# Attention, four-direction selective scan, offset blur and gated attention over eight images

A Trainium2 kernel in raw Bass, and a series of changes to it. Each change is traced through the code, then its result is given.

The kernel runs hand-written instruction streams for the sync, tensor, scalar, GpSimd and vector engines, ordered by semaphores. One image's attention comes first; a `Fori` loop then interleaves the attention of image `img + 1` with the scans of image `img`, in the order that `schedule` lists, and runs the later layers of image `img`; the last image's scans and later layers close the program. Matmul results go to the eight banks of `ps`, from which the scalar and vector engines evacuate them into SBUF, mostly into regions of the shared tensor `R_`. `Signal.at` turns an image and a count into a threshold, and SP raises each such semaphore by 1 at the start. Constants are loaded once by DMAs that count on `c_in`.

## The inputs

The reference program's inputs, by name, type and shape:

~~~text
x: float32 [8, 384, 32, 32]
L0_conv_qkvo_w: float32 [1536, 384, 1, 1]
L0_conv_qkvo_b: float32 [1536]
L0_conv_lepe_w: float32 [384, 1, 5, 5]
L0_conv_lepe_b: float32 [384]
L0_conv_proj_w: float32 [384, 384, 1, 1]
L0_conv_proj_b: float32 [384]
L1_conv_x_proj_weight: float32 [4, 44, 384]
L1_conv_dt_projs_weight: float32 [4, 384, 12]
L1_conv_dt_projs_bias: float32 [4, 384]
L1_conv_A_logs: float32 [1536, 16]
L1_conv_Ds: float32 [1536]
L1_conv_ln_weight: float32 [384]
L1_conv_ln_bias: float32 [384]
L2_conv_offset: float32 [48, 2]
L3_conv_wq: float32 [192, 384]
L3_conv_bq: float32 [192]
L3_conv_wk: float32 [192, 384]
L3_conv_bk: float32 [192]
L3_conv_wv: float32 [384, 384]
L3_conv_bv: float32 [384]
L3_conv_w_proj: float32 [384, 384]
L3_conv_b_proj: float32 [384]
L3_conv_bn_gamma: float32 [384]
L3_conv_bn_beta: float32 [384]
L3_conv_bn_mean: float32 [384]
L3_conv_bn_var: float32 [384]
L3_conv_w_se1: float32 [96, 384]
L3_conv_b_se1: float32 [96]
L3_conv_w_se2: float32 [384, 96]
L3_conv_b_se2: float32 [384]
~~~

## The kernel

This version passes the check below. Parts that the changes do not touch are left out, as marked.

~~~python
import numpy as np
import concourse.bass as bass
from concourse import mybir
from contextlib import ExitStack
F32 = mybir.dt.float32
ACT = mybir.ActivationFunctionType
ALU = mybir.AluOpType
AX = mybir.AxisListType
B, C, HH, WW = 8, 384, 32, 32
L = HH * WW
P = 128
NC = C // P
LB = L // P
HALF = 512
HEADS, HD = 12, 32
SC0 = HD ** -0.5
GH = 4
GROUPS0 = HEADS // GH
SB = 2 * LB
TB = 2 * LB * (GH // 2)
K, R, N = 4, 12, 16
XR = R + 2 * N
GN_ = 4
SLOTS = 5
STEPS1 = K * NC * N
HELD = 5
LAG = 2
POS, CPP = 48, 8
PG = POS // 4
QK3 = 192
QC3 = QK3 // 2
SE = C // 4
SC3 = 32.0 ** -0.5
GROUPS = 32
EPS = 1e-5
VEC = {n: i for i, n in enumerate(
    ["bq", "bk", "bv", "bo", "lepe_b", "proj_b", "D0", "D1", "D2", "D3", "ln_w", "ln_b",
     "dtb0", "dtb1", "dtb2", "dtb3", "bv3", "bproj3", "gamma", "beta", "mean", "var", "bse2"])}
NV = len(VEC)
DIRS = [(1, 0), (1, 1), (0, 0), (0, 1)]
def schedule(attention, scans):
    before = {}
    def put(u, *ev):
        before.setdefault(u, []).append(ev)
    per = STEPS1 // K
    for run in range(STEPS1 // GN_):
        u = GN_ * run + GN_ + LAG
        put(u, "y", run)
        if run >= 2 * per // GN_ - NC and run < 2 * per // GN_:
            put(u, "m", run - (2 * per // GN_ - NC))
    for k in range(1, K):
        for hf in range(2):
            put(per * k - 22 + 3 * hf, "x", k, hf)
        for c in range(NC):
            u = per * k - 6 + GN_ * c
            put(u, "d", k, 2 * c)
            put(u + 1, "d", k, 2 * c + 1)
            put(u + 2, "l", k, c)
            put(u + 4, "t", k, c)
    whole = STEPS1 // GROUPS0
    first = whole // 4
    for g in range(GROUPS0):
        u0 = whole * g
        for n in range(SB):
            put(u0 + n * first // SB, "S", SB * g + n)
            put(u0 + n * first // SB, "R", SB * g + n)
        put(u0 + first, "N", g)
        for j in range(TB):
            u = u0 + first + j * (whole - first) // TB
            put(u, "T", TB * g + j)
            put(u, "E", TB * g + j)
            if j:
                put(u, "V", TB * g + j - 1)
                if j == TB // 2:
                    put(u, "O", 2 * g)
        put(u0 + whole, "V", TB * g + TB - 1)
        put(u0 + whole, "O", 2 * g + 1)
    order = [("x", 0, hf) for hf in range(2)]
    for c in range(NC):
        order += [("d", 0, 2 * c), ("d", 0, 2 * c + 1)]
    for c in range(NC):
        order += [("l", 0, c), ("t", 0, c)]
    for u in range(STEPS1 + LAG + 1):
        evs = before.get(u, [])
        order += [ev for ev in evs if ev[0] in "VO"] + [ev for ev in evs if ev[0] not in "VO"]
        if u < STEPS1 + LAG:
            order.append(("s", u))
    return [ev for ev in order if (attention if ev[0] in "SRNTEVO" else scans)]
def bursts_so_far(order):
    seen, out = dict.fromkeys("STxd", 0), []
    for ev in order:
        out.append(dict(seen))
        if ev[0] in seen:
            seen[ev[0]] += 1
    return out
def place(i):
    k, u = i // (STEPS1 // K), i % (STEPS1 // K)
    return i, k, u // GN_ % NC, GN_ * (u // (NC * GN_)) + u % GN_
def slot_used(i):
    k, n = i // N, i % N
    return STEPS1 // K * k + NC * GN_ * (n // GN_) + (NC - 1) * GN_ + n % GN_ + 1
class Signal:
    def __init__(self, handle, per):
        self.h, self.per = handle, per
    def at(self, img, n):
        return img * self.per + (n + 1)
def build(nc, t):
    ctx = ExitStack()
    with ctx:
        def sb(name, cols, parts=P):
            return ctx.enter_context(nc.sbuf_tensor(name, [parts, cols], F32))
        signals = []
        def sem(name, per):
            s = Signal(ctx.enter_context(nc.semaphore(name)), per)
            if per:
                signals.append(s)
            return s
# ... lines 118 to 131 left out
        X = sb("X", NC * L)
        R_ = sb("R", 47 * 1024)
        gn0_t = sb("gn0_t", 40)
        ps = ctx.enter_context(nc.psum_tensor("ps", [P, 8, HALF], F32))
        ga = group_avg[:, :].rearrange("p (a b m) -> p a b m", a=NC, b=NC)
        X3 = X[:, :].rearrange("p (c l) -> p c l", c=NC)
        def reg(at, words):
            return R_[:, at:at + words]
        def vec(name, c):
            i = VEC[name] * NC + c
            return vecs[:, i:i + 1]
        def banks(b):
            return ps[:, b:b + 2, :].rearrange("p b n -> p (b n)")
        K1 = 1024
        def chunks(at):
            return reg(at, NC * L).rearrange("p (c l) -> p c l", c=NC)
        def blocks(at):
            return reg(at, NC * L).rearrange("p (b c) -> p b c", b=LB)
        def weights(at, cols):
            return reg(at, NC * cols).rearrange("p (c o) -> p c o", c=NC)
# ... lines 152 to 157 left out
        mx = sb("mx", 2 * GH * LB)
        own = sb("own_block", LB)
        xn0 = chunks(16 * K1)
        xa0 = chunks(19 * K1)
# ... lines 162 to 195 left out
        at3 += NC * (2 * QK3 + 2 * C + SE)
        wse2 = R_[0:SE, at3:at3 + C]
        mx4 = mx[:, :].rearrange("p (r b f) -> p r b f", r=GH, b=LB)
        qb = derived[:, 0:3]
# ... lines 200 to 203 left out
        tmp_d = derived[:, 14:20]
        c_in = sem("consts_loaded", 0)
        pre_v = sem("pre_vector", 0)
        pre_a = sem("pre_scalar", 0)
# ... lines 208 to 232 left out
        qk_ps = sem("qk_projected", 6)
        qk_sb = sem("qk_evacuated", 6)
        vt_ps = sem("vT_projected", LB)
        vt_sb = sem("vT_evacuated", LB)
# ... lines 237 to 286 left out
        x3 = sem("x3_ready", 1)
        p3_ps = sem("qk3_in_psum", 4)
        p3_sb = sem("qk3_evacuated", 4)
        v3_ps = sem("vT3_in_psum", LB)
        v3_sb = sem("vT3_evacuated", LB)
        s3_ps = sem("scores3_ready", LB)
        s3_mx = sem("rowmax3_ready", LB)
        s3_ex = sem("probs3_ready", LB)
        s3_nm = sem("probs3_normalized", LB)
        s3_tp = sem("probs3T_in_psum", LB)
        s3_ts = sem("probs3T_ready", LB)
        y3_ps = sem("y3_in_psum", 2 * NC)
        y3_sb = sem("y3_evacuated", 2 * NC)
        se_pool = sem("pooled_ready", 1)
        se_h = sem("se_hidden_in_psum", 1)
        se_hr = sem("se_hidden_ready", 1)
        se_z = sem("se_logits_in_psum", 1)
        se_zb = sem("se_logits_ready", 1)
        se_e = sem("se_exp_ready", 1)
        se_w = sem("gated_weights_ready", 1)
        f_ps = sem("proj3_in_psum", NC)
        f_sb = sem("out_ready", NC)
        out_st = sem("out_stored", 16)
        bc_d = t["bc_scratch"]
        sx_d = t["shift_scratch"]
        s2_d = t["rows_scratch"]
        o2_d = t["blur_scratch"]
        block = ctx.enter_context(nc.Block())
        def img3(a, img):
            return a[img].rearrange("(c p) l -> p c l", p=P)
        def transposed(ap):
            return ap.rearrange("p (h w) -> p w h", w=WW)
        @block.sync
        def _(sp):
            for s in signals:
                sp.sem_inc(s.h, 1)
            for name, dst in [("ident", ident[:, :]), ("group_avg", group_avg[:, :]), ("vecs", vecs[:, :]),
                              ("vec96", vec96[0:QC3, :]), ("lepe_w", lepe_w[:, :]), ("A_logs", negA[:, :]),
                              ("w_xproj", w_xproj[:, :]),
                              ("row_index", R_[:, 0:1]), ("col_row", R_[:, 32:64]), ("own_block", own[:, :])]:
                sp.dma_start(dst, t[name]).then_inc(c_in.h, 16)
            with nc.allow_non_contiguous_dma(reason="48 offsets, once"):
                for q in range(4):
                    src = t["offset"][q * PG:(q + 1) * PG, :].rearrange("g d -> (g d)")
                    sp.dma_start(R_[32 * q:32 * q + 32, 64:64 + 2 * PG],
                                 src[None, :].to_broadcast([32, 2 * PG])).then_inc(c_in.h, 16)
                src = t["offset"].rearrange("g d -> (g d)")
                sp.dma_start(R_[:, 96:96 + 2 * POS], src[None, :].to_broadcast([P, 2 * POS])).then_inc(c_in.h, 16)
            sp.wait_ge(pre_v.h, 2)
            sp.dma_start(sx_d, shifts).then_inc(pre_st.h, 16)
            sp.wait_ge(pre_st.h, 16)
            def before_attention(img):
                sp.dma_start(xa0, img3(t["x"], img)).then_inc(xa_in.h, 16)
                sp.dma_start(w0a, t["w_qkvo"][:, :, 0:3 * C]).then_inc(wa_in.h, 16)
            def scans(img):
                for k in range(K):
                    at = 64 * (k % 2)
                    sp.wait_ge(dt_ps.h, dt_ps.at(img, 2 * NC * max(k - 1, 0)))
                    sp.dma_start(w_dt[at + 32:at + 32 + R, :], t["w_dt"][:, k * C:(k + 1) * C]).then_inc(wd_in.h, 16)
                    sp.wait_ge(xd_sb.h, xd_sb.at(img, 2 * k + 2))
                    sp.dma_start(bc_d[k, 0:N], xdbl[at:at + N, :]).then_inc(bc_st.h, 16)
                    if k:
                        sp.wait_ge(hc_sb.h, hc_sb.at(img, slot_used(k * N - SLOTS)))
                    sp.dma_start(bc_d[k, N:], xdbl[at + N:at + 2 * N, :]).then_inc(bc_st.h, 16)
                    sp.wait_ge(bc_st.h, bc_st.at(img, 32 * (k + 1)))
                    for n in range(N):
                        i = k * N + n
                        if i >= SLOTS and n:
                            sp.wait_ge(hc_sb.h, hc_sb.at(img, slot_used(i - SLOTS)))
                        rows = bc_d[k].rearrange("(t n) l -> n t l", t=2)[n]
                        sp.dma_start(bc[i % SLOTS], rows[None, :, :].to_broadcast([P, 2, L])).then_inc(bc_ld[i % SLOTS].h, 16)
            def after_scans(img):
                sp.wait_ge(y_ps.h, y_ps.at(img, STEPS1))
                sp.dma_start(shifts, sx_d).then_inc(ws_in.h, 16)
                for name, dst in [("wq3", wq3), ("wk3", wk3), ("wv3", wv3), ("wp3", wp3), ("wse1", wse1), ("wse2", wse2)]:
                    sp.dma_start(dst, t[name]).then_inc(w3_in.h, 16)
                sp.wait_ge(gn_out.h, gn_out.at(img, 2))
                sp.dma_start(s2_d.rearrange("(c p) l -> p c l", p=P), xn2).then_inc(s2_st.h, 16)
                sp.wait_ge(s2_st.h, s2_st.at(img, 16))
# ... lines 366 to 374 left out
            def store_out(img):
                sp.wait_ge(f_sb.h, f_sb.at(img, NC))
                sp.dma_start(img3(t["out"], img), X3).then_inc(out_st.h, 16)
# ... lines 378 to 381 left out
            def load_residual(img):
                sp.dma_start(X3, img3(t["x"], img)).then_inc(xr_in.h, 16)
# ... lines 384 to 402 left out
        def _(pe):
# ... lines 404 to 410 left out
            def group_mean_of(img, g):
                pe.wait_ge(gn_stat.h, gn_stat.at(img, g + 1))
                group_mean(gn_t[:, 0:3], 0).then_inc(gn_mean.h, 1)
            def group_var_of(img, g):
                pe.wait_ge(gn_dev.h, gn_dev.at(img, g + 1))
                group_mean(gn_t[:, 16:19], 8).then_inc(gn_var.h, 1)
            def group_norm(img, g):
                group_mean_of(img, g)
                group_var_of(img, g)
            def project(dst, lhs, rhs, parts=P):
                for hf in range(2):
                    for c in range(NC):
                        mm = pe.matmul(dst[0:parts, hf * HALF:(hf + 1) * HALF], lhs[:, c], rhs(c, hf),
                                       start=c == 0, stop=c == NC - 1)
                return mm
            def rows_of(x):
                return lambda c, hf: x[:, c, hf * HALF:(hf + 1) * HALF]
# ... lines 428 to 432 left out
            def before_attention(img, norm=None):
                pe.wait_ge(g0_stat.h, g0_stat.at(img, 1))
                group_mean(gn0_t[:, 0:3], 0).then_inc(g0_mean.h, 1)
                pe.wait_ge(g0_dev.h, g0_dev.at(img, 1))
                group_mean(gn0_t[:, 16:19], 8).then_inc(g0_var.h, 1)
                pe.wait_ge(g0_out.h, g0_out.at(img, 1))
                pe.wait_ge(wa_in.h, wa_in.at(img, 16))
                for i in range(6):
                    if i >= 2:
                        pe.wait_ge(qk_sb.h, qk_sb.at(img, i - 1))
                    project(banks(2 * (i % 2)), w0a[:, :, i * P:(i + 1) * P], rows_of(xa0)).then_inc(qk_ps.h, 1)
                    if i == 3 and norm is not None:
                        group_mean_of(norm, 0)
                    if i == 4 and norm is not None:
                        group_var_of(norm, 0)
                for b in range(LB):
                    if b >= 2:
                        pe.wait_ge(vt_sb.h, vt_sb.at(img, b - 1))
                    for c in range(NC):
                        mm = pe.matmul(ps[:, 4 + b % 2, 0:C], xa0[:, c, b * P:(b + 1) * P], w0a[:, c, 2 * C:3 * C],
                                       start=c == 0, stop=c == NC - 1)
                    mm.then_inc(vt_ps.h, 1)
            def attention(img, kind, a, so_far, scans=0):
                if kind == "S":
                    g, qc, hf = a // SB, a % SB // 2, a % 2
                    if a == 0:
                        pe.wait_ge(qk_sb.h, qk_sb.at(img, 6))
                        pe.wait_ge(vt_sb.h, vt_sb.at(img, LB))
                    bank = 0 if scans else 4 * (a % 2)
# ... lines 462 to 500 left out
                                  q4[row:row + HD, g, qh * HALF:(qh + 1) * HALF], start=True, stop=False)
                    for j in range(2):
                        row = HD * (2 * pair + j)
                        mm = pe.matmul(ps[:, bank + j, :], ones[row:row + LB, :],
                                       maxrow[row:row + LB, 4 * qh:4 * qh + 4, :], start=False, stop=True)
                    mm.then_inc(t_ps.h, 1)
                if kind == "V":
                    g, qh, kb, pair = a // TB, a % TB // (2 * LB), a % (2 * LB) // 2, a % 2
                    if kb == 0 and pair == 0 and a:
                        pe.wait_ge(o_sb.h, o_sb.at(img, 2 * g + qh))
                    pe.wait_ge(t_exp.h, t_exp.at(img, a + 1))
                    for j in range(2):
                        row = HD * (2 * pair + j)
                        pe.matmul(ps[row:row + HD, 2, :], vT[:, kb, P * g + row:P * g + row + HD], pT[a % 2][:, j, :],
                                  start=kb == 0, stop=kb == LB - 1)
                    for j in range(2):
                        row = HD * (2 * pair + j)
                        mm = pe.matmul(ps[row:row + HD, 3, :], ones[:, 0:HD], pT[a % 2][:, j, :],
                                       start=kb == 0, stop=kb == LB - 1)
                    mm.then_inc(pv_ps.h, 1)
            def turn_v(img, m):
                if m:
                    pe.wait_ge(lv_sb.h, lv_sb.at(img, m))
                turn_blocks(4, lambda b: vT[:, b, m * P:(m + 1) * P]).then_inc(lv_ps.h, 1)
            def after_attention(img):
                pe.wait_ge(g0_again.h, g0_again.at(img, 1))
                pe.wait_ge(wb_in.h, wb_in.at(img, 32))
                pe.wait_ge(o_sb.h, o_sb.at(img, 2 * GROUPS0))
                for m in range(NC):
                    if m == 2:
                        pe.wait_ge(vo_sb.h, vo_sb.at(img, 1))
                    project(banks(2 * (m % 2)), wo0[:, :, m * P:(m + 1) * P], rows_of(xn0)).then_inc(vo_ps.h, 1)
                pe.wait_ge(r_sb.h, r_sb.at(img, NC))
                for m in range(NC):
                    if m == 2:
                        pe.wait_ge(x1.h, x1.at(img, 1))
                    project(banks(2 * (m % 2)), wp0[:, :, m * P:(m + 1) * P], rows_of(res)).then_inc(p0_ps.h, 1)
            wx = w_xproj[:, :].rearrange("p (c k r) -> p c k r", c=NC, k=K)
            def bank0_free(img, so_far, attention):
                if attention:
                    pe.wait_ge(qk_sb.h, qk_sb.at(img, 6))
                if attention and so_far["S"]:
                    pe.wait_ge(s_max.h, s_max.at(img, so_far["S"]))
                if attention and so_far["T"]:
                    pe.wait_ge(t_exp.h, t_exp.at(img, so_far["T"]))
            def scan(img, kind, k, u=0, so_far=None, attention=0):
                if kind in "xdlt":
                    cols, back = DIRS[k]
                if kind in "sym":
                    u = k
                if kind == "m":
                    c = u
                    pe.wait_ge(y_sb.h, y_sb.at(img, STEPS1 // 2 // GN_ - NC + c + 1))
                    turn_blocks(4, lambda b: ysum[:, b, c * P:(c + 1) * P]).then_inc(mg_ps.h, 1)
                    pe.wait_ge(mg_sb.h, mg_sb.at(img, c + 1))
                    turn_blocks(4, lambda b: turned[:, b * P:(b + 1) * P]).then_inc(mg_tp.h, 1)
                if kind == "x":
                    if k == 0 and u == 0:
                        pe.wait_ge(gn_out.h, gn_out.at(img, 1))
                    if u:
                        pe.wait_ge(xd_sb.h, xd_sb.at(img, 2 * k + 1))
                    elif k:
                        pe.wait_ge(dt_abs.h, dt_abs.at(img, 2 * NC * k))
                    bank0_free(img + 1, so_far, attention)
                    for c in range(NC):
                        rhs = U[:, c, :]
                        rhs = transposed(rhs)[:, u * 16:u * 16 + 16, :] if cols else rhs[:, u * HALF:(u + 1) * HALF]
                        mm = pe.matmul(ps[0:XR, 0, :], wx[:, c, cols + 2 * back, :], rhs, start=c == 0, stop=c == NC - 1)
                    mm.then_inc(xd_ps.h, 1)
                if kind == "d":
                    c, hf = u // 2, u % 2
                    at = 64 * (k % 2) + 32
                    if u == 0:
                        pe.wait_ge(xd_sb.h, xd_sb.at(img, 2 * k + 2))
                        pe.wait_ge(wd_in.h, wd_in.at(img, 16 * (k + 1)))
                    else:
                        pe.wait_ge(dt_abs.h, dt_abs.at(img, 2 * NC * k + u))
                    bank0_free(img + 1, so_far, attention)
                    pe.matmul(ps[:, 0, :], w_dt[at:at + R, c * P:(c + 1) * P], xdbl[at:at + R, hf * HALF:(hf + 1) * HALF],
                              start=True, stop=True).then_inc(dt_ps.h, 1)
# ... lines 581 to 667 left out
                def turn3(u):
                    pe.wait_ge(s3_nm.h, s3_nm.at(img, u + 1))
                    if u:
                        pe.wait_ge(s3_ts.h, s3_ts.at(img, u))
                    for b in range(LB):
                        mm = pe.matmul(ps[:, 4 + b // 4, (b % 4) * P:(b % 4 + 1) * P],
                                       prob3[u % 2][:, b * P:(b + 1) * P], ident[:, :],
                                       start=True, stop=True, is_transpose=True)
                    mm.then_inc(s3_tp.h, 1)
                def values3(hf):
                    pe.wait_ge(s3_ts.h, s3_ts.at(img, 4 * hf + 4))
                    for m in range(NC):
                        i = hf * NC + m
                        if i >= 2:
                            pe.wait_ge(y3_sb.h, y3_sb.at(img, i - 1))
                        for b in range(LB):
                            mm = pe.matmul(ps[:, 6 + i % 2, :], vT3[:, b, m * P:(m + 1) * P], prT3[hf][:, b, :],
                                           start=b == 0, stop=b == LB - 1)
                        mm.then_inc(y3_ps.h, 1)
                for u in range(LB + 1):
                    if u < LB:
                        scores3(u)
                    if u >= 1:
                        turn3(u - 1)
                    if u == 5:
                        values3(0)
                values3(1)
                pe.wait_ge(se_pool.h, se_pool.at(img, 1))
                for c in range(NC):
                    mm = pe.matmul(ps[0:SE, 0, 0:1], wse1[:, c, :], se_t[:, 8 + c:9 + c], start=c == 0, stop=c == NC - 1)
                mm.then_inc(se_h.h, 1)
                pe.wait_ge(se_hr.h, se_hr.at(img, 1))
                for c in range(NC):
                    mm = pe.matmul(ps[:, 1, c:c + 1], wse2[:, c * P:(c + 1) * P], se_t[0:SE, 12:13], start=True, stop=True)
                mm.then_inc(se_z.h, 1)
                pe.wait_ge(se_w.h, se_w.at(img, 1))
                pe.wait_ge(y3_sb.h, y3_sb.at(img, 2 * NC))
                for m in range(NC):
                    if m == 2:
                        pe.wait_ge(f_sb.h, f_sb.at(img, 1))
                    project(banks(2 * (m % 2)), wg3[:, :, m * P:(m + 1) * P], rows_of(y3)).then_inc(f_ps.h, 1)
            pe.wait_ge(c_in.h, 16 * 15)
            before_attention(0)
            order = schedule(True, False)
            for ev, so_far in zip(order, bursts_so_far(order)):
                attention(0, *ev, so_far)
            for m in range(NC):
                turn_v(0, m)
            after_attention(0)
            with pe.Fori(0, B - 1) as img:
                before_attention(img + 1, norm=img)
                order = schedule(True, True)
                for ev, so_far in zip(order, bursts_so_far(order)):
                    if ev[0] in "SRNTEVO":
                        attention(img + 1, *ev, so_far, scans=1)
                    else:
                        scan(img, *ev, so_far=so_far, attention=1)
                layers_1_to_3(img)
                after_attention(img + 1)
            group_norm(B - 1, 0)
            for ev in schedule(False, True):
                scan(B - 1, *ev)
            layers_1_to_3(B - 1, ahead=False)
        @block.scalar
        def _(act):
            act.wait_ge(c_in.h, 16 * 15)
            act.activation(negA[:, :], negA[:, :], ACT.Exp).then_inc(pre_a.h, 1)
            act.wait_ge(pre_v.h, 1)
            for which, n in enumerate((PG, POS)):
                at = 1024 + which * 8192
                for lo, wide in [(at, n * 32)] + [(at + 2048 + 64 * j, n) for j in range(5)]:
                    act.activation(R_[:, lo:lo + wide], R_[:, lo:lo + wide], ACT.Exp, scale=-2.0).then_inc(pre_a.h, 1)
            act.wait_ge(pre_v.h, 3)
            def before_attention(img):
                for i in range(6):
                    act.wait_ge(qk_ps.h, qk_ps.at(img, i + 1))
                    if i < 3:
                        act.activation(q4[:, i, :], banks(2 * (i % 2)), ACT.Identity, bias=qb[:, i:i + 1], scale=SC0)\
                            .then_inc(qk_sb.h, 1)
                    else:
                        act.activation(k4[:, i - 3, :], banks(2 * (i % 2)), ACT.Identity, bias=vec("bk", i - 3))\
                            .then_inc(qk_sb.h, 1)
            def attention(img, kind, a, scans=0):
                if kind == "E":
                    bank = 0 if scans else 4 * (a % 2)
                    act.wait_ge(t_ps.h, t_ps.at(img, a + 1))
                    if a >= 2:
                        act.wait_ge(pv_ps.h, pv_ps.at(img, a - 1))
                    act.activation(pT[a % 2].rearrange("p j q -> p (j q)"), banks(bank), ACT.Exp).then_inc(t_exp.h, 1)
            def pad_v(img, m):
                act.wait_ge(lv_ps.h, lv_ps.at(img, m + 1))
                if m:
                    act.wait_ge(lp_sb.h, lp_sb.at(img, m))
                inner = vpad.rearrange("p (h w) -> p h w", w=36)[:, 2:34, 2:34]
                act.activation(inner, banks(4).rearrange("p (h w) -> p h w", w=WW), ACT.Identity, bias=vec("bv", m))\
                    .then_inc(lv_sb.h, 1)
            def after_attention(img):
                for m in range(NC):
                    act.wait_ge(vo_ps.h, vo_ps.at(img, m + 1))
                    if m == 2:
                        act.wait_ge(r_sb.h, r_sb.at(img, 1))
                    act.activation(gate0[m % 2], banks(2 * (m % 2)), ACT.Identity, bias=vec("bo", m)).then_inc(vo_sb.h, 1)
            def scan(img, kind, k, u=0):
                if kind in "xdlt":
                    cols, back = DIRS[k]
# ... lines 773 to 807 left out
            def layers_1_to_3(img, ahead=True):
                for c in range(NC):
                    act.wait_ge(lt_ps.h, lt_ps.at(img, c + 1))
                    if c == 2:
                        act.wait_ge(x2.h, x2.at(img, 1))
                    act.activation(gel[c % 2], banks(2 * (c % 2)), ACT.Gelu, bias=vec("ln_b", c), scale=vec("ln_w", c))\
                        .then_inc(g_sb.h, 1)
                if ahead:
                    pad_v(img + 1, 0)
                for r in range(6):
                    act.wait_ge(m2_ps.h, m2_ps.at(img, r + 1))
                    act.activation(mid2[:, 4 * r:4 * r + 4, :].rearrange("p a m -> p (a m)"), ps[:, r % 2, :], ACT.Copy)\
                        .then_inc(m2_sb.h, 1)
                if ahead:
                    pad_v(img + 1, 1)
                    pad_v(img + 1, 2)
                for i in range(4):
                    act.wait_ge(p3_ps.h, p3_ps.at(img, i + 1))
                    if i < 2:
                        act.activation(q3[0:QC3, i, :], banks(2 * (i % 2))[0:QC3, :], ACT.Identity,
                                       bias=qb3[0:QC3, i:i + 1], scale=SC3).then_inc(p3_sb.h, 1)
                    else:
                        act.activation(k3[0:QC3, i - 2, :], banks(2 * (i % 2))[0:QC3, :], ACT.Identity,
                                       bias=vec96[0:QC3, i:i + 1]).then_inc(p3_sb.h, 1)
                def exps3(u):
                    act.wait_ge(s3_mx.h, s3_mx.at(img, u + 1))
                    if u >= 2:
                        act.wait_ge(s3_tp.h, s3_tp.at(img, u - 1))
                    act.activation(prob3[u % 2], banks(2 * (u % 2)), ACT.Exp, bias=se_t[:, 16 + u:17 + u],
                                   accum_out=se_t[:, 24 + u:25 + u]).then_inc(s3_ex.h, 1)
                def turned3(u):
                    act.wait_ge(s3_tp.h, s3_tp.at(img, u + 1))
                    hf, j = u // 4, u % 4
                    act.activation(prT3[hf][:, :, j * P:(j + 1) * P], banks(4).rearrange("p (b q) -> p b q", b=LB),
                                   ACT.Copy).then_inc(s3_ts.h, 1)
                def values3(hf):
                    for m in range(NC):
                        i = hf * NC + m
                        act.wait_ge(y3_ps.h, y3_ps.at(img, i + 1))
                        act.activation(y3[:, m, hf * HALF:(hf + 1) * HALF], ps[:, 6 + i % 2, :], ACT.Identity,
                                       bias=vec("bv3", m), accum_out=se_t[:, i:i + 1]).then_inc(y3_sb.h, 1)
                for u in range(LB + 1):
                    if u < LB:
                        exps3(u)
                    if u >= 1:
                        turned3(u - 1)
                    if u == 5:
                        values3(0)
                values3(1)
                act.wait_ge(se_zb.h, se_zb.at(img, 1))
                act.activation(se_t[:, 36:39], se_t[:, 33:36], ACT.Exp, scale=-1.0).then_inc(se_e.h, 1)
            before_attention(0)
            for ev in schedule(True, False):
                attention(0, *ev)
            for m in range(NC):
                pad_v(0, m)
            after_attention(0)
            with act.Fori(0, B - 1) as img:
                before_attention(img + 1)
                for ev in schedule(True, True):
                    if ev[0] in "SRNTEVO":
                        attention(img + 1, *ev, scans=1)
                    else:
                        scan(img, *ev)
# ... lines 872 to 877 left out
        def _(pool):
            pool.memset(half_neg[:, :], -0.5).then_inc(pre_g.h, 1)
            pool.wait_ge(pre_g.h, 1)
            pool.wait_ge(pre_v.h, 3)
            pool.tensor_tensor(inv3, tmp_d[:, 0:3], half_neg[:, 0:3], ALU.pow).then_inc(pre_g.h, 1)
            def before_attention(img):
                pool.wait_ge(g0_eps.h, g0_eps.at(img, 1))
                pool.tensor_tensor(gn0_t[:, 32:35], gn0_t[:, 24:27], half_neg[:, 0:3], ALU.pow).then_inc(g0_rstd.h, 1)
            def group_norm(img, g):
                pool.wait_ge(gn_eps.h, gn_eps.at(img, g + 1))
                pool.tensor_tensor(gn_t[:, 32:35], gn_t[:, 24:27], half_neg[:, 0:3], ALU.pow).then_inc(gn_rstd.h, 1)
            def scan(img, kind, k, u=0):
                if kind in "xdlt":
                    cols, back = DIRS[k]
                if kind in "sym":
                    u = k
                if kind == "t":
                    c = u
                    pool.wait_ge(dt_sum.h, dt_sum.at(img, k * NC + c + 1))
                    u_in, d_in, d_out = U[:, c, :], dt[:, c, :], dtu[:, c, :]
                    if cols:
                        u_in = transposed(u_in)
                        d_in, d_out = (a.rearrange("p (w h) -> p w h", h=HH) for a in (d_in, d_out))
                    pool.tensor_tensor(d_out, d_in, u_in, ALU.mult).then_inc(dt_sb.h, 1)
                if kind == "s" and u < STEPS1:
                    i, k, c, n = place(u)
                    pool.wait_ge(h_sb.h, h_sb.at(img, i + 1))
                    pool.tensor_tensor(state[i % HELD], state[i % HELD], bc[(k * N + n) % SLOTS][:, 1, :], ALU.mult)\
                        .then_inc(hc_sb.h, 1)
            def layers_1_to_3(img, ahead=True):
                pool.wait_ge(ln_st.h, ln_st.at(img, 1))
                pool.tensor_tensor(ln_t[:, 16:24], ln_t[:, 24:32], half_neg[:, 0:8], ALU.pow).then_inc(ln_r.h, 1)
                group_norm(img, 1)
                group_norm(img, 2)
            before_attention(0)
            with pool.Fori(0, B - 1) as img:
                before_attention(img + 1)
                group_norm(img, 0)
                for ev in schedule(False, True):
                    scan(img, *ev)
                layers_1_to_3(img)
            group_norm(B - 1, 0)
            for ev in schedule(False, True):
                scan(B - 1, *ev)
            layers_1_to_3(B - 1, ahead=False)
        @block.vector
        def _(v):
            v.wait_ge(c_in.h, 16 * 15)
            v.memset(shifts, 0.0)
            sidx, yrow = R_[:, 0:1], R_[:, 32:64]
            kinds = []
            for which, (n, off) in enumerate(((PG, R_[:, 64:64 + 2 * PG].rearrange("p (g d) -> p g d", d=2)[:, :, 1]),
                                              (POS, R_[:, 96:96 + 2 * POS].rearrange("p (g d) -> p g d", d=2)[:, :, 0]))):
                at = 1024 + which * 8192
                expo = R_[:, at:at + n * 32].rearrange("p (g y) -> p g y", y=32)
                band = R_[:, at + 4096:at + 4096 + n * 32].rearrange("p (g y) -> p g y", y=32)
                taps = [R_[:, at + 2048 + 64 * j:at + 2048 + 64 * j + n] for j in range(5)]
                rnd, sub, moved, keep, tot = (R_[:, at + 3072 + 64 * j:at + 3072 + 64 * j + n] for j in range(5))
                MAGIC = 12582912.0
                v.tensor_scalar(rnd, off, MAGIC, None, ALU.add)
                v.drain()
                v.tensor_scalar(rnd, rnd, MAGIC, None, ALU.subtract)
                v.drain()
                v.tensor_tensor(sub, off, rnd, ALU.subtract)
                v.drain()
                v.tensor_scalar(sub, sub, 0.5, -0.5, ALU.min, ALU.max)
                v.tensor_scalar(moved, rnd, sidx, None, ALU.add)
                v.drain()
                v.tensor_scalar(keep, moved, 0.0, None, ALU.is_ge)
                v.tensor_scalar(tot, moved, 31.0, None, ALU.is_le)
                v.drain()
                v.tensor_tensor(keep, keep, tot, ALU.mult)
                v.tensor_tensor(band, moved[:, :, None].to_broadcast([P, n, 32]),
                                yrow[:, None, :].to_broadcast([P, n, 32]), ALU.subtract)
                v.drain()
                v.tensor_tensor(expo, band, sub[:, :, None].to_broadcast([P, n, 32]), ALU.add)
                v.drain()
                v.tensor_tensor(expo, expo, expo, ALU.mult)
                v.tensor_tensor(band, band, band, ALU.mult)
                v.drain()
                v.tensor_scalar(band, band, 4.5, None, ALU.is_le)
                for j in range(5):
                    v.tensor_scalar(taps[j], sub, float(j - 2), None, ALU.add)
                v.drain()
                for j in range(5):
                    ins = v.tensor_tensor(taps[j], taps[j], taps[j], ALU.mult)
                kinds.append((n, expo, band, taps, keep, tot))
            ins.then_inc(pre_v.h, 1)
            v.wait_ge(pre_a.h, 1 + 2 * 6)
            for which, (n, expo, band, taps, keep, tot) in enumerate(kinds):
# ... lines 968 to 986 left out
            def vec3(name):
                return vecs[:, VEC[name] * NC:VEC[name] * NC + NC]
# ... lines 989 to 1033 left out
            def before_attention(img, norm=None):
                v.wait_ge(xa_in.h, xa_in.at(img, 16))
                channel_stats(xa0, gn0_t).then_inc(g0_stat.h, 1)
                v.wait_ge(g0_mean.h, g0_mean.at(img, 1))
                deviation(gn0_t).then_inc(g0_dev.h, 1)
                v.wait_ge(g0_var.h, g0_var.at(img, 1))
                v.tensor_scalar(gn0_t[:, 24:27], ps[:, 7, 8:11], EPS, None, ALU.add).then_inc(g0_eps.h, 1)
                v.wait_ge(g0_rstd.h, g0_rstd.at(img, 1))
                normalize(xa0, xa0, gn0_t).then_inc(g0_out.h, 1)
                if norm is not None:
                    group_norm(norm, 0, U)
                for b in range(LB):
                    v.wait_ge(vt_ps.h, vt_ps.at(img, b + 1))
                    v.tensor_copy(vT[:, b, :], ps[:, 4 + b % 2, 0:C]).then_inc(vt_sb.h, 1)
            def attention(img, kind, a, scans=0):
                if kind == "R":
                    g, qc, hf = a // SB, a % SB // 2, a % 2
# ... lines 1051 to 1053 left out
                if kind == "N":
# ... lines 1055 to 1058 left out
                    v.tensor_tensor(maxrow, ps[:, 0:1, 0:P].to_broadcast([P, LB, P]),
                                    own[:, :, None].to_broadcast([P, LB, P]), ALU.mult).then_inc(n_row.h, 1)
                if kind == "O":
                    g, qh = a // 2, a % 2
# ... lines 1063 to 1215 left out
            for ev in schedule(True, False):
                attention(0, *ev)
            for m in range(NC):
                depthwise(0, m)
            after_attention(0)
            with v.Fori(0, B - 1) as img:
                before_attention(img + 1, norm=img)
                for ev in schedule(True, True):
                    if ev[0] in "SRNTEVO":
                        attention(img + 1, *ev, scans=1)
                    else:
                        scan(img, *ev)
                layers_1_to_3(img)
                after_attention(img + 1)
            group_norm(B - 1, 0, U)
            for ev in schedule(False, True):
                scan(B - 1, *ev)
            layers_1_to_3(B - 1, ahead=False)
def _chunks(a):
    return np.ascontiguousarray(a.reshape(NC, P, -1).transpose(1, 0, 2).reshape(P, -1))
def kernel(**inputs):
    import concourse.bacc as bacc
    from concourse.bass_utils import run_bass_kernel_spmd
    a = {n: np.asarray(v) for n, v in inputs.items()}
    ds, dtb = a["L1_conv_Ds"].reshape(K, C), a["L1_conv_dt_projs_bias"]
    qb_ = a["L0_conv_qkvo_b"]
    cols = [qb_[0:C], qb_[C:2 * C], qb_[2 * C:3 * C], qb_[3 * C:], a["L0_conv_lepe_b"], a["L0_conv_proj_b"],
            ds[0], ds[1], ds[2], ds[3], a["L1_conv_ln_weight"], a["L1_conv_ln_bias"], dtb[0], dtb[1], dtb[2], dtb[3],
            a["L3_conv_bv"], a["L3_conv_b_proj"], a["L3_conv_bn_gamma"], a["L3_conv_bn_beta"], a["L3_conv_bn_mean"],
            a["L3_conv_bn_var"], a["L3_conv_b_se2"]]
    vecs = np.stack([v.reshape(NC, P) for v in cols]).transpose(2, 0, 1).reshape(P, NV * NC)
    bq3, bk3 = a["L3_conv_bq"].reshape(2, QC3), a["L3_conv_bk"].reshape(2, QC3)
    vec96 = np.stack([bq3[0], bq3[1], bk3[0], bk3[1], a["L3_conv_b_se1"]], axis=1)
    xw = a["L1_conv_x_proj_weight"]
    xw = np.concatenate([xw[:, R:], xw[:, :R]], axis=1)
    chan = np.arange(C) // (C // GROUPS)
    same = (chan[:, None] == chan[None, :]).astype(np.float32) / (C // GROUPS)
    ga = same.reshape(NC, P, NC, P).transpose(1, 0, 2, 3).reshape(P, -1)
    w3 = lambda w: _chunks(w.T).reshape(P, NC, -1)
    arrays = {
        "x": a["x"].reshape(B, C, L),
        "ident": np.eye(P, dtype=np.float32),
        "group_avg": ga,
        "vecs": vecs, "vec96": vec96,
        "lepe_w": _chunks(a["L0_conv_lepe_w"].reshape(C, 25)),
        "A_logs": a["L1_conv_A_logs"].reshape(K, NC, P, N).transpose(2, 0, 1, 3).reshape(P, -1),
        "w_xproj": _chunks(xw.transpose(2, 0, 1).reshape(C, K * XR)),
        "w_dt": a["L1_conv_dt_projs_weight"][[cols + 2 * back for cols, back in DIRS]].transpose(2, 0, 1).reshape(R, K * C),
        "w_proj0": w3(a["L0_conv_proj_w"].reshape(C, C)),
        "row_index": (np.arange(P) % 32).astype(np.float32).reshape(P, 1),
        "col_row": np.tile(np.arange(32, dtype=np.float32), (P, 1)),
        "offset": a["L2_conv_offset"],
        "own_block": (np.arange(P)[:, None] % 32 == np.arange(LB)[None, :]).astype(np.float32),
        "w_qkvo": w3(a["L0_conv_qkvo_w"].reshape(4 * C, C)),
        "wq3": w3(a["L3_conv_wq"]), "wk3": w3(a["L3_conv_wk"]), "wv3": w3(a["L3_conv_wv"]),
        "wp3": w3(a["L3_conv_w_proj"]), "wse1": w3(a["L3_conv_w_se1"]), "wse2": a["L3_conv_w_se2"].T,
    }
    nc = bacc.Bacc("TRN2", target_bir_lowering=False, num_devices=1, dynamic_dma_scratch_size=8192)
    t, feed = {}, {}
    for name, v in arrays.items():
        feed["in_" + name] = np.ascontiguousarray(v)
        t[name] = nc.dram_tensor("in_" + name, v.shape, F32, kind="ExternalInput").ap()
    t["out"] = nc.dram_tensor("out_0", (B, C, L), F32, kind="ExternalOutput").ap()
    for name, shape in [("bc_scratch", (K, 2 * N, L)), ("shift_scratch", (P, (POS + PG) * P)),
                        ("rows_scratch", (C, L)), ("blur_scratch", (C, L))]:
        t[name] = nc.dram_tensor(name, shape, F32, kind="Internal").ap()
    build(nc, t)
    r = run_bass_kernel_spmd(nc, [feed], core_ids=[0])
    return r.results[0]["out_0"].reshape(B, C, HH, WW)
~~~

## The check

Each version is built for the chip and then run in the instruction-level simulator with its race detector on. The run must end, and the outputs must be finite and agree with the reference within bounds. A version can fail by a data race (a PSUM bank conflict among them), a semaphore race, a deadlock, NaN or inf, wrong values, a read of memory that it has not written, or a refusal by the build. The simulator fills memory that was never written with NaN and refuses most reads of bytes that still belong to an earlier tile.

## Change 1, to the kernel above

~~~diff
--- before.py
+++ after.py
@@ -323,7 +323,7 @@
             for name, dst in [("ident", ident[:, :]), ("group_avg", group_avg[:, :]), ("vecs", vecs[:, :]),
                               ("vec96", vec96[0:QC3, :]), ("lepe_w", lepe_w[:, :]), ("A_logs", negA[:, :]),
                               ("w_xproj", w_xproj[:, :]),
-                              ("row_index", R_[:, 0:1]), ("col_row", R_[:, 32:64]), ("own_block", own[:, :])]:
+                              ("row_index", R_[:, 0:1]), ("col_row", R_[:, 32:64])]:
                 sp.dma_start(dst, t[name]).then_inc(c_in.h, 16)
             with nc.allow_non_contiguous_dma(reason="48 offsets, once"):
                 for q in range(4):
@@ -537,8 +537,6 @@
                     project(banks(2 * (m % 2)), wp0[:, :, m * P:(m + 1) * P], rows_of(res)).then_inc(p0_ps.h, 1)
             wx = w_xproj[:, :].rearrange("p (c k r) -> p c k r", c=NC, k=K)
             def bank0_free(img, so_far, attention):
-                if attention:
-                    pe.wait_ge(qk_sb.h, qk_sb.at(img, 6))
                 if attention and so_far["S"]:
                     pe.wait_ge(s_max.h, s_max.at(img, so_far["S"]))
                 if attention and so_far["T"]:
@@ -706,7 +704,7 @@
                     if m == 2:
                         pe.wait_ge(f_sb.h, f_sb.at(img, 1))
                     project(banks(2 * (m % 2)), wg3[:, :, m * P:(m + 1) * P], rows_of(y3)).then_inc(f_ps.h, 1)
-            pe.wait_ge(c_in.h, 16 * 15)
+            pe.wait_ge(c_in.h, 16 * 14)
             before_attention(0)
             order = schedule(True, False)
             for ev, so_far in zip(order, bursts_so_far(order)):
@@ -730,7 +728,7 @@
             layers_1_to_3(B - 1, ahead=False)
         @block.scalar
         def _(act):
-            act.wait_ge(c_in.h, 16 * 15)
+            act.wait_ge(c_in.h, 16 * 14)
             act.activation(negA[:, :], negA[:, :], ACT.Exp).then_inc(pre_a.h, 1)
             act.wait_ge(pre_v.h, 1)
             for which, n in enumerate((PG, POS)):
@@ -922,9 +920,10 @@
             layers_1_to_3(B - 1, ahead=False)
         @block.vector
         def _(v):
-            v.wait_ge(c_in.h, 16 * 15)
+            v.wait_ge(c_in.h, 16 * 14)
             v.memset(shifts, 0.0)
             sidx, yrow = R_[:, 0:1], R_[:, 32:64]
+            v.tensor_scalar(own[:, :], yrow[:, 0:LB], sidx, None, ALU.is_equal)
             kinds = []
             for which, (n, off) in enumerate(((PG, R_[:, 64:64 + 2 * PG].rearrange("p (g d) -> p g d", d=2)[:, :, 1]),
                                               (POS, R_[:, 96:96 + 2 * POS].rearrange("p (g d) -> p g d", d=2)[:, :, 0]))):
@@ -1265,7 +1264,6 @@
         "row_index": (np.arange(P) % 32).astype(np.float32).reshape(P, 1),
         "col_row": np.tile(np.arange(32, dtype=np.float32), (P, 1)),
         "offset": a["L2_conv_offset"],
-        "own_block": (np.arange(P)[:, None] % 32 == np.arange(LB)[None, :]).astype(np.float32),
         "w_qkvo": w3(a["L0_conv_qkvo_w"].reshape(4 * C, C)),
         "wq3": w3(a["L3_conv_wq"]), "wk3": w3(a["L3_conv_wk"]), "wv3": w3(a["L3_conv_wv"]),
         "wp3": w3(a["L3_conv_w_proj"]), "wse1": w3(a["L3_conv_w_se1"]), "wse2": a["L3_conv_w_se2"].T,
~~~

The change drops the `own_block` load and host array, computes `own` on the vector engine, lowers three `c_in` waits to 14 transfers, and removes the `qk_sb` wait from `bank0_free`. Two things are to be checked: whether `own` is complete and equal to the old table when step `N` reads it, and whether every `scan` matmul into bank 0 still follows the scalar engine's evacuation of that bank.

Nine named loads, four from `range(4)` and one more make 14 increments of 16, and the three waits ask for `16 * 14`. `row_index` holds p % 32 and `col_row` holds 0 to 31, so `is_equal` over `yrow[:, 0:LB]` rebuilds the table. `v.drain()` follows in the prologue, before step `N` reads `own` on the same engine. That place holds.

In `before_attention(img + 1, norm=img)` projection `i` writes `banks(2 * (i % 2))`, so `i` = 4 fills banks 0 and 1. The last `qk_sb` wait there, at `i` = 5, asks for 4 evacuations, numbers 0 to 3. The value projections use banks 4 and 5 and wait on the vector engine's `vt_sb`.

`schedule(True, True)` opens with `("x", 0, 0)`, ahead of any `S`. Its `gn_out` wait concerns group normalisation, and `bank0_free` sees zero `S` and `T`. The matmul into `ps[0:XR, 0, :]` can write bank 0 while the scalar engine's activation for `i` = 4 still reads it: a data race.

Verdict: it fails with a data race.

Result: the version failed with a data race.

~~~text
PsumBankConflict: PSUM bank conflict (core 0): PE WRITE(ps) and the earlier Activation READ(ps) both use PSUM bank 0, partitions 0-31, and nothing orders them: the earlier instruction is Activation instruction #126 and engine PE is only synchronized with Activation instructions through #125. Two engines may not access one 2048-byte PSUM bank within the same 32-partition quadrant at the same time, reads included and whether or not their bytes overlap (here partitions 0-127 on Activation and 0-43 on PE): the bank is one single-ported RAM per partition and the hardware does not arbitrate. On trn2 the NEFF runs to completion and NRT reports TRAINIUM_NC_ERROR_TYPE_PSUM_COLLISION (NRT_EXEC_COMPLETED_WITH_ERR, code 1004), a colliding read can return corrupted data and a colliding Activation or DVE write is mostly dropped; measured for every pairing of a PE write, an Activation read or write and a DVE read or write in one block, clean across quadrants and across banks. Order the two with a semaphore wait, or put them on different banks. (neuron-cc's scheduler fences such pairs, in a pass concourse does not run; Tile serializes the accesses to each PSUM bank.)
[cut]
~~~

## Change 2, to the kernel above

~~~diff
--- before.py
+++ after.py
@@ -922,9 +922,10 @@
             layers_1_to_3(B - 1, ahead=False)
         @block.vector
         def _(v):
-            v.wait_ge(c_in.h, 16 * 15)
+            v.wait_ge(c_in.h, 16 * 14)
             v.memset(shifts, 0.0)
             sidx, yrow = R_[:, 0:1], R_[:, 32:64]
+            v.tensor_scalar(own[:, :], yrow[:, 0:LB], sidx, None, ALU.is_equal)
             kinds = []
             for which, (n, off) in enumerate(((PG, R_[:, 64:64 + 2 * PG].rearrange("p (g d) -> p g d", d=2)[:, :, 1]),
                                               (POS, R_[:, 96:96 + 2 * POS].rearrange("p (g d) -> p g d", d=2)[:, :, 0]))):
~~~

The change lowers the vector engine's `c_in` wait from 15 transfers to 14 and adds a `tensor_scalar` that fills `own`; the `own_block` load stays. Two things are to be checked: whether a `c_in` count of 16 * 14 shows that all constants the vector engine reads have landed, and whether the DMA write and the vector write of `own` are ordered.

SP issues ten named loads, four from `range(4)` and one more, each with `.then_inc(c_in.h, 16)`: 15 transfers, 240 in all, issued without a wait between them. The Trainium skill's page "DMA: Bandwidth & Descriptors" states that completion is not FIFO per issuing engine and that DMAs sharing a semaphore fill each other's counts. So 224 can be reached by the first fourteen, by the last fourteen or by another mix. The missing bytes may belong to `row_index`, `col_row` or the offsets, which `sidx`, `yrow` and `off` read next. `v.wait_ge(c_in.h, 16 * 14)` names no definite set of transfers: a semaphore race, and on a chip the constants may be stale.

`own` has two writers, the `own_block` load and the new `tensor_scalar`. Only that same wait stands between them, and 224 does not cover the load, so the two writes are unordered although they carry equal values. This second fault is met later, because the wait precedes the `tensor_scalar` in the vector stream.

Verdict: it fails with a semaphore race.

Result: the version failed with a semaphore race.

~~~text
SemaphoreRace: DVE (I-13868) waits for semaphore $100 consts_loaded >= 224, which can be met by SP (I-156) (incremented it to 16), SP (I-157) (incremented it to 32), SP (I-158) (incremented it to 48), SP (I-159) (incremented it to 64), SP (I-160) (incremented it to 80), SP (I-161) (incremented it to 96), SP (I-162) (incremented it to 112), SP (I-163) (incremented it to 128), SP (I-164) (incremented it to 144), SP (I-165) (incremented it to 160), SP (I-166) (incremented it to 176), SP (I-167) (incremented it to 192), SP (I-168) (incremented it to 208), SP (I-169) (incremented it to 224) and also by SP (I-157) (incremented it to 32), SP (I-158) (incremented it to 48), SP (I-159) (incremented it to 64), SP (I-160) (incremented it to 80), SP (I-161) (incremented it to 96), SP (I-162) (incremented it to 112), SP (I-163) (incremented it to 128), SP (I-164) (incremented it to 144), SP (I-165) (incremented it to 160), SP (I-166) (incremented it to 176), SP (I-167) (incremented it to 192), SP (I-168) (incremented it to 208), SP (I-169) (incremented it to 224), SP (I-170) (incremented it to 240): on hardware the wait may pass after either.
~~~

## Change 3, to the kernel above

~~~diff
--- before.py
+++ after.py
@@ -323,7 +323,7 @@
             for name, dst in [("ident", ident[:, :]), ("group_avg", group_avg[:, :]), ("vecs", vecs[:, :]),
                               ("vec96", vec96[0:QC3, :]), ("lepe_w", lepe_w[:, :]), ("A_logs", negA[:, :]),
                               ("w_xproj", w_xproj[:, :]),
-                              ("row_index", R_[:, 0:1]), ("col_row", R_[:, 32:64]), ("own_block", own[:, :])]:
+                              ("row_index", R_[:, 0:1]), ("col_row", R_[:, 32:64])]:
                 sp.dma_start(dst, t[name]).then_inc(c_in.h, 16)
             with nc.allow_non_contiguous_dma(reason="48 offsets, once"):
                 for q in range(4):
@@ -706,7 +706,7 @@
                     if m == 2:
                         pe.wait_ge(f_sb.h, f_sb.at(img, 1))
                     project(banks(2 * (m % 2)), wg3[:, :, m * P:(m + 1) * P], rows_of(y3)).then_inc(f_ps.h, 1)
-            pe.wait_ge(c_in.h, 16 * 15)
+            pe.wait_ge(c_in.h, 16 * 14)
             before_attention(0)
             order = schedule(True, False)
             for ev, so_far in zip(order, bursts_so_far(order)):
@@ -730,7 +730,7 @@
             layers_1_to_3(B - 1, ahead=False)
         @block.scalar
         def _(act):
-            act.wait_ge(c_in.h, 16 * 15)
+            act.wait_ge(c_in.h, 16 * 14)
             act.activation(negA[:, :], negA[:, :], ACT.Exp).then_inc(pre_a.h, 1)
             act.wait_ge(pre_v.h, 1)
             for which, n in enumerate((PG, POS)):
@@ -922,9 +922,10 @@
             layers_1_to_3(B - 1, ahead=False)
         @block.vector
         def _(v):
-            v.wait_ge(c_in.h, 16 * 15)
+            v.wait_ge(c_in.h, 16 * 14)
             v.memset(shifts, 0.0)
             sidx, yrow = R_[:, 0:1], R_[:, 32:64]
+            v.tensor_scalar(own[:, :], yrow[:, 0:LB], sidx, None, ALU.is_equal)
             kinds = []
             for which, (n, off) in enumerate(((PG, R_[:, 64:64 + 2 * PG].rearrange("p (g d) -> p g d", d=2)[:, :, 1]),
                                               (POS, R_[:, 96:96 + 2 * POS].rearrange("p (g d) -> p g d", d=2)[:, :, 0]))):
@@ -1265,7 +1266,6 @@
         "row_index": (np.arange(P) % 32).astype(np.float32).reshape(P, 1),
         "col_row": np.tile(np.arange(32, dtype=np.float32), (P, 1)),
         "offset": a["L2_conv_offset"],
-        "own_block": (np.arange(P)[:, None] % 32 == np.arange(LB)[None, :]).astype(np.float32),
         "w_qkvo": w3(a["L0_conv_qkvo_w"].reshape(4 * C, C)),
         "wq3": w3(a["L3_conv_wq"]), "wk3": w3(a["L3_conv_wk"]), "wv3": w3(a["L3_conv_wv"]),
         "wp3": w3(a["L3_conv_w_proj"]), "wse1": w3(a["L3_conv_w_se1"]), "wse2": a["L3_conv_w_se2"].T,
~~~

The change removes the `own_block` load and its host array, fills `own` with an `is_equal` of `yrow` and `sidx`, and lowers the three `c_in` waits to 14 transfers. Two things are to be checked: whether exactly 14 DMAs now increment `c_in`, and whether the computed `own` matches the removed table and is finished before step `N` reads it.

The list now names nine loads: `ident`, `group_avg`, `vecs`, `vec96`, `lepe_w`, `A_logs`, `w_xproj`, `row_index` and `col_row`. `range(4)` adds four offset loads and the `R_[:, 96:96 + 2 * POS]` load adds one. That is 14 transfers of 16, or 224, and the tensor, scalar and vector engines each wait for `16 * 14`. The threshold equals the total, so it is reachable and is met only when every load has landed.

`sidx` is p % 32 and `yrow[:, 0:LB]` is 0 to 7 on every partition. `is_equal` gives 1 where p % 32 equals the column, which is the removed table, and both inputs are covered by the 224. `own` is a tensor of its own, `sb("own_block", LB)`, outside the reused `R_`.

The vector engine writes it and step `N` reads it there. After the write come the first `rnd` instruction and `v.drain()`; the Trainium skill's page "PSUM — Partial Sum Buffer" states that a drain waits for the engine to go fully idle. Step `N` comes after the prologue, so it reads finished values.

Verdict: it passes the check.

Result: the version passed the check.
